# A change to a kernel

A Trainium2 kernel in raw Bass. Each change is traced through the code before it is run; then its result is given, and at the end why.

## The inputs

From the reference program:

~~~python
kernel_name = 'mk_seq_postln_d1_jaxref_r4_4f130a'
~~~

The reference program's inputs, by name, type and shape:

~~~text
L0_attn_x: float32 [4, 512, 1024]
L0_attn_wq: float32 [1024, 1024]
L0_attn_wk: float32 [1024, 256]
L0_attn_wv: float32 [1024, 256]
L0_attn_wo: float32 [1024, 1024]
L0_ffn_gate_t: int32 [3584, 1024]
L0_ffn_up_t: int32 [3584, 1024]
L0_ffn_down_t: int32 [1024, 3584]
L0_ffn_gate_s: float32 [3584]
L0_ffn_up_s: float32 [3584]
L0_ffn_down_s: float32 [1024]
~~~

## The kernel

This version passes the check below. Parts that the changes do not touch are left out, as marked.

~~~python
import collections
import itertools
from contextlib import ExitStack
import numpy as np
import concourse.bass as bass
from concourse import mybir
from concourse.alu_op_type import AluOpType as ALU
F32, F16, BF16, I32 = mybir.dt.float32, mybir.dt.float16, mybir.dt.bfloat16, mybir.dt.int32
ACT = mybir.ActivationFunctionType
P = 128
B, S, D = 4, 512, 1024
NH, NKV, HD = 32, 8, 32
REP = NH // NKV
FF = 3584
KD = D // P
NT = S // P
TILES = B * NT
HALF = 512
UH = 8
UNITS = NH // UH
NU = B * UNITS
UG = UH // REP
FC = FF // P
EPS = 1e-5
THETA = 10000.0
STK = 3 * HD
MROWS = 2
STKM = STK + MROWS
X_UP, W_UP = 2.0 ** 6, 2.0 ** 8
PROJ_DOWN = 1.0 / (X_UP * W_UP)
QK_UP = 2.0 ** 4
ATT_UP = 2.0 ** 6
OUT_DOWN = 1.0 / (ATT_UP * W_UP)
SCORE_DOWN = 1.0 / QK_UP ** 2
MAX_ONE = QK_UP ** 2
X1_UP = 2.0 ** 8
HID_BOUND = float(D) ** 2 / 2.0 ** 13
MASKED = -1.0e30
ROW_HEADS = (4, 2, 1, 1)
ROW_USES = [(i, h) for i in range(NT) for h in range(0, UH, ROW_HEADS[i])]
OUT_SLOTS = (4, 5, 7, 8, 9, 11, 12, 13, 14, 14, 15, 15)
NROW = len(ROW_USES)
KEY_HEADS = (1, 1, 2, 4)
KEY_USES = [(G, j, h) for G in range(UG) for j in reversed(range(NT)) for h in range(0, REP, KEY_HEADS[j])]
NKEY = len(KEY_USES)
SLOT = 46.0
HOP = .15
LANDS = 1.9
PAGE_MOVES, FORM_MOVES, TURN_MOVES, FORMS_MOVE = 1.85, .95, 1.31, 3.3
HELD = 1e9
PROJ_US = {"q": 2.62, "kv": 5.2, "out": 5.2}
QS = 3
NNAT = 2
FIRST = (("x", 0, 0), ("wq", 0, 0), ("wq", 0, 1), ("wkv", 0, 0), ("wkv", 0, 1), ("wkv", 0, 2), ("wkv", 0, 3), ("x", 0, 1), ("x", 0, 2), ("x", 0, 3), ("wq", 1, 0), ("wq", 1, 1))
NFIRST = len(FIRST)
PE, SC, VE, PO, SY = "PE", "ACT", "DVE", "POOL", "SP"
PASSES = 2
PT = TILES // PASSES
PAIRS = PT // 2
NF = FC // 2
ROUNDS = PASSES * NF
USES = 2 * ROUNDS
ND = 6
PLAIN = 2 * (ND - 1)
DOWN_ROUNDS = [list(range(p * NF + 2 * d, p * NF + (2 * d + 2 if d < ND - 1 else NF))) for p in range(PASSES) for d in range(ND)]
DOWN_OF = {r: q for q, rounds in enumerate(DOWN_ROUNDS) for r in rounds}
A_FORMS = {"A11": 0, "A12": 1, "S3": 2, "A22": 3, "S1": 4, "S2": 5, "S4": 6}
B_FORMS = {"B11": 0, "B21": 1, "T1": 2, "T2": 3, "B22": 4, "T3": 5, "T4": 6}
PRODUCTS = [("P", False, "A11", "B11"), ("Y", False, "A12", "B21"), ("Z", False, "S1", "T1"), ("P", True, "S2", "T2"),
            ("Z", True, "S4", "B22"), ("P", True, "S3", "T3"), ("P", True, "A22", "T4")]
NPR = len(PRODUCTS)
def bank_set(use):
    return 2 if use in (1, 3) else use % 2
PRODUCT_ORDER = [(use, i) for use in range(USES) for i in range(NPR)]
for use in range(USES - 1):
    if use != 2 * NF - 1:
        at = PRODUCT_ORDER.index((use, NPR - 1))
        PRODUCT_ORDER[at:at + 2] = reversed(PRODUCT_ORDER[at:at + 2])
PRODUCT_N = {which: n + 1 for n, which in enumerate(PRODUCT_ORDER)}
BLOCKS = [(0, 0), (0, 1), (1, 1), (1, 0)]
DOWN_PRODUCTS = [(False, "A11", "B11", (0, 0)), (False, "S1", "T1", (1, 1)), (True, "S2", "T2", (0, 1)), (True, "S4", "B22", (0, 1)),
                 (True, "S3", "T3", (1, 1)), (False, "A12", "B21", (0, 0)), (True, "A22", "T4", (1, 0))]
DOWN_B = {"B11": 0, "T3": 1, "B21": 2, "B22": 3, "T1": 4, "T2": 5, "T4": 6}
DOWN_MADE = ["T1", "T3", "T2", "T4"]
HID_FORMS = ["A11", "S3", "A22", "S1", "S2", "A12", "S4"]
HID_MADE = ["S3", "S1", "S2", "S4"]
HID_PLAIN = ["A11", "A21", "A22", "A12"]
DOWNS = [(q, m) for q in range(PASSES * ND) for m in range(PAIRS * NPR if ND <= q < PASSES * ND - 1 else 2 * PT)]
DOWN_N = {which: n for n, which in enumerate(DOWNS)}
def plain(n):
    return n < NF or n % NF >= PLAIN
def hid_forms(n):
    return HID_PLAIN if plain(n) else HID_FORMS
HID_BASE = [sum(len(hid_forms(r)) for r in range(n)) for n in range(ROUNDS + 1)]
def down_block(q, m):
    if plain(DOWN_ROUNDS[q][0]):
        return divmod(m, 2)
    pair, i = divmod(m, NPR)
    odd, half = DOWN_PRODUCTS[i][3]
    return 2 * pair + odd, half
def down_before(q, m):
    earlier = [w for w in DOWNS[:DOWN_N[q, m]] if w[0] // ND == q // ND and down_block(*w) == down_block(q, m)]
    return earlier[-1] if earlier else None
DOWN_BEFORE = {which: down_before(*which) for which in DOWNS}
DOWN_LAST = {q: (q, m) for q, m in DOWNS}
def done_with(q, i):
    return [w for w in DOWNS if w[0] == q and down_block(*w)[0] == i][-1]
def room_after(n):
    p, r = divmod(n, NF)
    if p == 0:
        return DOWN_OF[r - 4] if r > 3 else None
    return DOWN_OF[p * NF + min(r - 3, PLAIN - 1)] if r > 2 else p * ND - 1
MADE = ["B11", "B21", "B22", "T1", "T3", "T2", "T4"]
FORM_LOADS = [(p, product[3], pair) for p in range(PASSES) for product in PRODUCTS for pair in range(PAIRS)]
FLIGHT = 3
FORM_RANK = 1.4
class Waits:
    def __init__(self, engine):
        self.engine, self.passed = engine, {}
    def wait_ge(self, sem, n):
        if n > self.passed.get(id(sem), 0):
            self.passed[id(sem)] = n
            self.engine.wait_ge(sem, n)
class Plan:
    def __init__(self):
        self.pieces, self.order, self.norms = {}, {e: [] for e in (PE, SC, VE, PO, SY)}, []
    def put(self, engine, rank, us, *name, after=(), takes=None, frees=None, lands=HOP, moves=0.0):
        assert name not in self.pieces, name
        self.pieces[name] = (engine, rank, us, after, takes, frees, lands, moves)
# ... lines 130 to 140 left out
        bank, barred = collections.defaultdict(float), collections.defaultdict(list)
# ... lines 142 to 144 left out
        for _ in self.pieces:
# ... lines 146 to 180 left out
    def nth(self, engine, *kinds):
        chosen = [(k, w) for k, w in self.order[engine] if k in kinds]
        return {(k, *w): i + 1 for i, (k, w) in enumerate(chosen)}
def attention_plan(plan):
    put = plan.put
    def units(u):
        return u // UNITS, u % UNITS
# ... lines 188 to 199 left out
        at = ranks[what, b, j]
        before = n - 2 if n >= NFIRST + 2 else NFIRST - 1 if what == "wo" else -1
# ... lines 202 to 215 left out
        at = len(items) // 2
# ... lines 217 to 228 left out
    for n, (at, long, (what, w, t)) in enumerate(groups):
# ... lines 230 to 250 left out
        one = ("k" if what == "kv" else "q", w, t)
# ... lines 252 to 260 left out
        old = w - QS if one[0] == "q" else UNITS * (w - 1) - 1
# ... lines 262 to 264 left out
        b, _ = units(u)
        at = SLOT * (u - 1) - 10.0
# ... lines 267 to 282 left out
        b, _ = units(u)
        q = u * UG + G
        last, old = divmod(q - 1, UG), divmod(q - 2, UG)
        at = SLOT * (u + (m % NKEY) / NKEY)
        cols = KEY_HEADS[j] * (S - j * P)
        one = (u, G, j, h)
# ... lines 289 to 311 left out
def att_late(tile):
    return tile in (TILES - 3, TILES - 1)
def att_before(tile):
    earlier = [t for t in range(tile) if att_late(t) == att_late(tile)]
    return earlier[-1] if earlier else None
def output_done(plan, tile, end):
    put = plan.put
# ... lines 319 to 329 left out
    for form in MADE[2:] if odd else MADE[:2]:
        n = MADE.index(form)
        at = end + 7 + 2 * n
        before = (pair, MADE[n - 1]) if n else (pair - 1, MADE[-1])
# ... lines 334 to 343 left out
def stats_free(plan, n):
    return [("norm", plan.norms[n - 2])] if n > 1 else []
def normed(plan, row, after, end):
    put = plan.put
    put(VE, end, .7, "norm_stats", row, after=after + ([("norm_stats", plan.norms[-1])] if plan.norms else []))
    put(PO, end + 1, 2.0, "newton", row, after=[("norm_stats", row)])
    put(SC, end + 4, 1.1, "norm", row, after=[("newton", row)])
    plan.norms.append(row)
def use_before(use):
    return use - 2 if use > 1 and use != 5 else None
def ffn_plan(plan):
    put = plan.put
    one = 8 * .216
    start = SLOT * NU + 6.0
    outputs = [("proj", "out", TILES - 1, 1, KD - 1)]
    over = outputs + [("xF_store", p, MADE[-1]) for p in range(TILES // 2)] + [("x1_store", t) for t in range(TILES)]
    scores = [("score_k", NU - 1, *KEY_USES[-1])]
    attention = [("pv", NU - 1, UG - 1, 0), ("sums", NU - 1, UG - 1)]
    clock, use_at, down_at = start, {}, {}
    left = list(DOWNS)
    for n in range(ROUNDS):
        for w in range(2):
            use_at[2 * n + w] = clock
            clock += NPR * one
            for _ in range(4 if n < NF else 10):
                if left and DOWN_ROUNDS[left[0][0]][-1] < n:
                    down_at[left.pop(0)] = clock
                    clock += one if n < NF else one / 2
        while n % NF == NF - 1 and left and DOWN_ROUNDS[left[0][0]][-1] <= n:
            down_at[left.pop(0)] = clock
            clock += 2 * one
    def ended(use, i):
        return ("product", use // 2, use % 2, i)
    for use in range(USES):
        n, w = divmod(use, 2)
        at = use_at[use]
        for i, (_, _, _, form) in enumerate(PRODUCTS):
# ... lines 381 to 402 left out
        old = [[], [], []]
# ... lines 404 to 428 left out
        at = {form: use_at[use] + (2.8, 7.4, 8.4, 10)[k] * one + .8 for k, form in enumerate(HID_PLAIN)}
        at.update(S3=at["A21"] + 1.5, S1=at["A22"] + 1.5, S2=at["A22"] + 3, S4=at["A12"] + 1.5)
        forms, old = hid_forms(n), room_after(n)
        room = [("down", *DOWN_LAST[old])] if old is not None else []
        room += ([("acc", *DOWN_LAST[old])] if n >= NF else []) + (outputs if n > 1 else [])
        for f, form in enumerate(forms):
            k = HID_PLAIN.index(form) if form in HID_PLAIN else None
            before = [("hid_lo", n, forms[f - 1])] if f else []
            if form in HID_MADE:
# ... lines 438 to 443 left out
    for d, (q, m) in enumerate(DOWNS):
        at = down_at[q, m]
        p, part = divmod(q, ND)
        i, h = down_block(q, m)
        tile, rounds = p * PT + i, DOWN_ROUNDS[q]
        if not plain(rounds[0]):
            _, a_form, b_form, _ = DOWN_PRODUCTS[m % NPR]
            after = [("hid_lo", r, a_form) for r in rounds]
            after += [("d_form", r, b_form) if b_form in DOWN_MADE else ("d_in", r) for r in rounds]
        else:
            after = [("hid_lo", rounds[-1], HID_PLAIN[-1])]
            after += [("w_cast", 2, r, c) for r in rounds for c in range(2)] if p == 0 else [("d_in", r) for r in rounds]
        put(PE, at + 5, one * len(rounds) / (2 if plain(rounds[0]) else 4), "down", q, m, after=after + (
            [("down", *DOWNS[d - 1])] if d else [("att_scale", NU - 1, UG - 1)]) + ([("acc", *DOWNS[d - 2])] if d > 1 else []))
        room = [("acc", *DOWNS[d - 1])] if d else []
        if DOWN_BEFORE[q, m] is None:
            room += outputs if i == 0 else over
# ... lines 461 to 464 left out
            put(VE, at + one, 2.2, "acc", q, m, after=[("down", q, m), ("ds_scale", p), ("add_x1", tile)] + room + stats_free(plan, len(plan.norms)))
        if part == ND - 2 and (q, m) == done_with(q, i):
            put(PO, at + one + 1, 2.4, "scale_row", tile, after=[("acc", q, m), ("ds_scale", p)])
            put(SY, at + one, .4, "last_x1", tile, moves=PAGE_MOVES, after=over + ([("down", *DOWN_LAST[q - 1])] if p else []) + (
                [("add_x1", tile - 1)] if tile else []))
            put(VE, at + one + 5, 1.25, "add_x1", tile, after=[("scale_row", tile), ("last_x1", tile)])
        if h and part == ND - 1:
            normed(plan, TILES + tile, [("acc", q, m)], at + one + 1)
            put(SY, at + one + 8, .4, "out_store", tile, moves=PAGE_MOVES, after=[("norm", TILES + tile)])
    for p in range(PASSES):
        at = down_at[p * ND + ND - 2, 0]
        put(SY, at, .4, "ds_load", p, moves=PAGE_MOVES, after=over + ([("down", *DOWN_LAST[p * ND + ND - 3]), ("acc", *DOWN_LAST[p * ND - 1])] if p else []))
        put(VE, at + 4, 1.3, "ds_scale", p, after=[("ds_load", p), ("bound", 1)])
    pages = [(w, 0, c) for w in range(2) for c in range(2)]
    for n in range(NF):
        for w in range(2):
            pages += [(w, n + 1, c) for c in range(2) if n + 1 < NF] + [(2, n, w)]
    for i, (w, r, c) in enumerate(pages):
        use = 2 * r + w
        at = (use_at[use] - 12 if w < 2 else use_at[2 * r + 1] - 12 + c) if r else start
        put(SY, at - 6, .4, "w_load", w, r, c, moves=PAGE_MOVES, after=scores + ([("w_cast", *pages[i - 2])] if i > 1 else []))
        room = []
        if w < 2 and use > 3:
            room = [ended(use - 4, NPR - 1), ("w_store", use - 4)]
        if w == 2:
            room = outputs + ([("down", *DOWN_LAST[DOWN_OF[r - 4]]), ("d_store", r - 4)] if r > 3 else [])
        put(SC, at, 1.06, "w_cast", w, r, c, after=[("w_load", w, r, c)] + room + ([("w_cast", *pages[i - 1])] if i else []))
        if w < 2 and c == 1:
            for k in range(4):
                put(VE, at + 1 + .5 * k, .45, "w_form", use, k,
                    after=[("w_cast", w, r, 0), ("w_cast", w, r, 1)] + ([("w_form", use, k - 1)] if k else [("w_form", use - 1, 3)] if use else []))
            put(SY, at + 6, .4, "w_store", use, moves=FORMS_MOVE, after=[("w_form", use, 3)])
        if w == 2 and c == 1:
            put(SY, at + 6, .4, "d_store", r, moves=PAGE_MOVES, after=[("w_cast", w, r, 0), ("w_cast", w, r, 1)])
    for n in range(NF, ROUNDS):
        for use in range(2 * n, 2 * n + 2):
            put(SY, use_at[use] - 20, .4, "w_in", use, moves=FORMS_MOVE, after=[ended(use - 4, NPR - 1), ("w_store", use - 2 * NF)] + (
                [("w_store", use - 4)] if use - 4 < 2 * NF else []))
        at, old = use_at[2 * n + 1] - 6, room_after(n)
        put(SY, at, .4, "d_in", n, moves=PAGE_MOVES, after=[("d_store", n - NF), ("down", *DOWN_LAST[old])] + (
            [("acc", *DOWN_LAST[old])] if old == ND - 1 else []))
        if not plain(n):
            for k, form in enumerate(DOWN_MADE):
                put(VE, at + 6 + .5 * k, .45, "d_form", n, form, after=[("d_in", n)] + ([("d_form", n, DOWN_MADE[k - 1])] if k else []))
    for m, (p, form, pair) in enumerate(FORM_LOADS):
        i = [product[3] for product in PRODUCTS].index(form)
        at = SLOT * (NU - 2) + FORM_RANK * m if p == 0 else use_at[2 * NF - 1] + (i + 1) * one
# ... lines 512 to 514 left out
def block_kernel(nc, xT, x, wq, wkv, wo, gateT, upT, downT, gate_s, up_s, down_s,
                 rope, causal, identH, identB, out):
    x1_dram = nc.dram_tensor("x1_spill", [TILES, P, D], F32, kind="Internal").ap()
    att_dram = nc.dram_tensor("att_spill", [B, NT, P, 2, KD, P], F16, kind="Internal").ap()
    wF_dram = nc.dram_tensor("weight_forms_spill", [2 * NF, P, NPR * HALF], F16, kind="Internal").ap()
    wd_dram = nc.dram_tensor("w_down_spill", [NF, P, 2 * D], F16, kind="Internal").ap()
    xF_dram = nc.dram_tensor("x1_forms_spill", [TILES // 2, NPR, P, 2 * HALF], F16, kind="Internal").ap()
    plan = Plan()
    plan.put(VE, SLOT, .4, "bound", 0, after=[("proj", "q", 1, NT - 1, KD - 1)])
# ... lines 524 to 529 left out
    with ctx:
        def sem(name):
            return ctx.enter_context(nc.semaphore(name))
        def sb(where, name, shape, dt):
            return where.enter_context(nc.sbuf_tensor(name, [P, *shape], dt))
        bank = [ctx.enter_context(nc.psum_tensor(f"bank{i}", [P, HALF], F32)) for i in range(8)]
        TRANS, PV_BANK = 2, [7] * (NU * UG - 1) + [3]
# ... lines 537 to 548 left out
        A = ctx.enter_context(ExitStack())
# ... lines 550 to 578 left out
        BB = ctx.enter_context(ExitStack())
# ... lines 580 to 587 left out
        wd_f = [r[:, 2 * NPR * HALF:3 * NPR * HALF].rearrange("p (f c) -> p f c", f=NPR) for r in ring]
# ... lines 589 to 591 left out
        wd_p = [ring[i][:, at:at + 2 * D].rearrange("p (c d) -> p c d", c=2)
                for i, at in ((0, hid_end), (1, hid_end), (2, hid_end), (2, wd_end + 2 * D))]
        ds, x1_row = (ring[1][:, wd_end + 2 * D * i:wd_end + 2 * D * (i + 1)].bitcast(F32) for i in range(2))
        last = ring[2][:, wd_end:wd_end + 2 * D].bitcast(F32)
        acc = sb(BB, "acc", [PT, D], F32)
# ... lines 597 to 618 left out
        s_cast, s_wform = sem("w_cast"), sem("w_form")
        s_prod, s_copy, s_blk, s_silu, s_hid = sem("product"), sem("copied"), sem("block_sum"), sem("silu"), sem("hidden")
        s_hform, s_dform = sem("hid_form"), sem("down_form")
        s_wst, s_win = ([sem(f"weight_forms_{what}_dma{i}") for i in range(4)] for what in ("store", "load"))
        s_dst, s_din = [sem(f"w_down_store_dma{i}") for i in range(4)], [sem(f"w_down_load_dma{i}") for i in range(4)]
        s_hhi, s_hlo, s_down, s_acc = sem("hid_hi"), sem("hid_lo"), sem("down"), sem("acc")
# ... lines 625 to 632 left out
        for engine, kind in ((PO, "rope_add"), (SC, "nat_hi"), (VE, "nat_lo"), (SY, "stack")):
# ... lines 634 to 636 left out
        for engine, kind in ((SC, "split_hi"), (VE, "split_lo")):
# ... lines 638 to 641 left out
        cast_n = plan.nth(SC, "w_cast")
# ... lines 643 to 646 left out
        for engine, kind in ((VE, "x1_lo"), (SY, "xF_store")):
# ... lines 648 to 652 left out
        def row_of(tile):
            return page[tile % 2] if tile >= TILES - 2 else row[tile % 2]
        def x1_form_of(pair, form):
            even, odd = row_of(2 * pair), row_of(2 * pair + 1)
            left, right = slice(0, HALF), slice(HALF, D)
            return {"B11": even[:, left], "B21": even[:, right], "B22": odd[:, right], "T1": t1[:, :],
                    "T3": odd[:, left], "T2": t1[:, :], "T4": odd[:, left]}[form]
        def before_form(on, pair, form):
            on.wait_ge(s_norm, norm_n["norm", 2 * pair + (form not in ("B11", "B21"))])
            if form[0] == "T":
                on.wait_ge(s_x1f, form_n["x1_form", pair, form])
        def page_of(n):
            if n < NFIRST:
                return first_page[n], s_first[n], 1
            return page[n % 2][:, :], s_page[n % 2], (n - NFIRST) // 2 + 1
        def parts_of(what, b, j):
            if what == "x":
                return [xT_p[:, a, :, j * P:(j + 1) * P] for a in range(2)]
            if what == "wkv":
                return [wkv_p[:, a, 2 * j:2 * j + 2, :] for a in range(2)]
            if what == "wq":
                return [wq_p[:, a, 4 * j:4 * j + 4, b * UH * HD:(b + 1) * UH * HD] for a in range(2)]
            return [wo_p[:, a, j:j + 1, :] for a in range(2)]
        def source_of(what, b, j):
            if what == "wkv":
                return wkv[j]
            if what == "wo":
                return wo[:, j:j + 1, :]
            return (xT if what == "x" else wq)[b, j]
        def as_parts(what, page):
            return page.rearrange("p (k c) -> p k c", k={"x": KD, "wkv": 2, "wq": 4, "wo": 1}[what])
        hform_n = plan.nth(PO, "hid_form")
        dform_n = plan.nth(VE, "d_form")
        def lo_n(n, form):
            return HID_BASE[n] + hid_forms(n).index(form) + 1
        def place_of(n):
            return n % 4 if n < NF else (1, 2, 0, 3)[n % NF - PLAIN]
        def din_n(n):
            return (n - NF) // 4 + 1
        def hid_of(n, form):
            if plain(n):
                k = HID_PLAIN.index(form)
                return hid_p[place_of(n)][:, k], gate_t[:, k, :]
            made = {"S3": up_t[:, 0, :], "S1": up_t[:, 1, :], "S2": up_t[:, 2, :], "S4": up_t[:, 0, :]}
            return hid_f[n % NF % 3][:, HID_FORMS.index(form)], made[form] if form in made else gate_t[:, HID_PLAIN.index(form), :]
        def place_free(on, n):
            old = room_after(n)
            if old is not None:
                on.wait_ge(s_down, DOWN_N[DOWN_LAST[old]] + 1)
            on.wait_ge(s_last, 2 * PT * (n // NF))
        def key_n(u, G, j, h):
            return u * NKEY + KEY_USES.index((G, j, h))
        def kv_of(u, h):
            return (u % UNITS) * UG + h // REP
        PROJ_LAST_Q = max(n for w, n in proj_n.items() if w[0] != "out") + 1
        def stacked(on, r):
            for i in range(NNAT):
                on.wait_ge(s_stack[i], 16 * ((r - i) // NNAT + 1))
        def scores_over(on):
            on.wait_ge(s_proj, PROJ_LAST_Q)
            on.wait_ge(s_sk, NU * NKEY)
            stacked(on, len(rot_n) - 1)
            for n in range(MROWS):
                on.wait_ge(s_mrow[n], 16 * NU)
# ... lines 717 to 731 left out
        def projections_over(on):
            attention_over(on)
            on.wait_ge(s_proj, len(proj))
        def outputs_over(on):
            projections_over(on)
            on.wait_ge(s_lo, len(splits))
            on.wait_ge(s_xF, 16 * len(made_n))
            for i in range(2):
                on.wait_ge(s_x1[i], 8 * TILES)
                on.wait_ge(s_att[i], 16 * NU * UG)
        def tensor_program(e):
            on = Waits(e)
            def trans_free(key):
                n = trans_n[key]
                if n:
                    kind, which = trans[n - 1]
                    if kind == "max_tr":
                        on.wait_ge(s_mcopy, which[0] + 1)
                    else:
                        on.wait_ge(s_scale_att, 4 * (which[0] * UG + which[1]) + 1)
            tb = bank[TRANS][:, :].bitcast(F16)
            for kind, which in plan.order[PE]:
# ... lines 754 to 851 left out
                elif kind == "product":
# ... lines 853 to 861 left out
                    for pair in range(PAIRS):
                        on.wait_ge(s_xF_in[B_FORMS[b_form]][pair], 16 * (n // NF + 1))
                    on.wait_ge(s_exp, NU * NKEY)
                    on.wait_ge(s_max, NU * NROW)
# ... lines 866 to 872 left out
                    elif i == 0 and use:
                        on.wait_ge(s_hid if old % 2 else s_silu, 4 * (old // 2 + 1))
                    elif i == 1 and use:
                        on.wait_ge(s_copy, 3 * old + 1)
# ... lines 877 to 892 left out
                elif kind == "down":
                    q, m = which
                    n, rounds = DOWN_N[which], DOWN_ROUNDS[q]
                    to = down_bank[n % 2]
                    on.wait_ge(s_acc, n - 1)
                    on.wait_ge(s_scale_att, 4 * NU * UG)
                    if plain(rounds[0]):
                        i, h = divmod(m, 2)
                        cols = slice(h * HALF, (h + 1) * HALF)
                        on.wait_ge(s_hlo, HID_BASE[rounds[-1] + 1])
                        for r, c in itertools.product(rounds, range(2)):
                            if r < NF:
                                on.wait_ge(s_cast, cast_n["w_cast", 2, r, c])
                            else:
                                on.wait_ge(s_din[(r - NF) % 4], 16 * din_n(r))
                            k = BLOCKS.index((c, i % 2))
                            for a in range(2):
# ... lines 910 to 912 left out
                    else:
                        pair, i = divmod(m, NPR)
                        added, a_form, b_form, _ = DOWN_PRODUCTS[i]
                        for r in rounds:
                            on.wait_ge(s_hlo, lo_n(r, a_form))
                            if b_form in DOWN_MADE:
                                on.wait_ge(s_dform, dform_n["d_form", r, b_form])
                            else:
                                on.wait_ge(s_din[(r - NF) % 4], 16 * din_n(r))
                            for a in range(2):
                                t = nc.tensor.matmul(to[:, :], hid_f[r % NF % 3][:, HID_FORMS.index(a_form), a, pair * P:(pair + 1) * P],
                                                     wd_f[r % NF % 3][:, DOWN_B[b_form], :], start=not added and r == rounds[0] and a == 0,
                                                     stop=r == rounds[-1] and a == 1, skip_group_check=True)
                    t.then_inc(s_down, 1)
        def scalar_program(e):
            on = Waits(e)
# ... lines 929 to 934 left out
            for kind, which in plan.order[SC]:
# ... lines 936 to 992 left out
                elif kind == "w_cast":
                    n, (w, r, c) = w_n[which], which
                    on.wait_ge(s_wpage[n % 2], 16 * (n // 2 + 1))
                    if w < 2:
                        use = 2 * r + w
                        scores_over(on)
                        if use > 3:
                            on.wait_ge(s_prod, PRODUCT_N[use - 4, NPR - 1])
                            on.wait_ge(s_wst[use % 4], 16 * (use // 4))
                        to = w_form[:, use % 4, 2 * c:2 * c + 2, :].rearrange("p a b -> p (a b)")
                    else:
                        projections_over(on)
                        place_free(on, r)
                        on.wait_ge(s_dst[r % 4], 16 * (r // 4))
                        to = wd_p[place_of(r)][:, c, :]
                    nc.scalar.activation(to, w_page[n % 2][:, :].bitcast(I32), ACT.Copy).then_inc(s_cast, 1)
                elif kind == "copy":
                    n, w, i = which
# ... lines 1011 to 1014 left out
                    if n and plain(n - 1):
                        if w == 0:
                            on.wait_ge(s_hlo, HID_BASE[n - 1] + (1, 3, 2)[i])
                        else:
                            on.wait_ge(s_hid, 4 * (n - 1) + (1, 3, 2)[i])
                    elif n:
                        if w == 0:
# ... lines 1022 to 1026 left out
                elif kind == "silu":
# ... lines 1028 to 1032 left out
                    else:
                        on.wait_ge(s_prod, PRODUCT_N[2 * n, NPR - 1])
                        on.wait_ge(s_hlo, HID_BASE[n])
                    src = gate_t[:, k, :] if k < 3 else strassen[bank_set(2 * n)]["P"][:, :]
# ... lines 1037 to 1049 left out
        def vector_program(e):
            on = Waits(e)
            def half_stats(row, h, src):
                n = ln_n[row]
                on.wait_ge(s_norm, n - 1)
                nc.vector.bn_stats(stats[:, n % 2, h, :], src).then_inc(s_half, 1)
            for kind, which in plan.order[VE]:
# ... lines 1057 to 1079 left out
                    def tabled(m, lo, hi):
                        return tab[:, t:t + 1, 2 * kin + m, lo:hi].broadcast_to([P, UH, hi - lo])
# ... lines 1082 to 1149 left out
                elif kind == "norm_stats":
# ... lines 1151 to 1155 left out
                    on.wait_ge(s_stat, 3 * n + 1)
                    nc.vector.tensor_scalar(v, mv[:, slot, 1:2], EPS, None, ALU.add).then_inc(s_stat, 1)
                    on.wait_ge(s_stat, 3 * n + 2)
                    nc.vector.tensor_scalar(r.bitcast(I32), v.bitcast(I32), -0.5, float(0x5F3759DF),
# ... lines 1160 to 1165 left out
                elif kind == "bound":
# ... lines 1167 to 1174 left out
                    on.wait_ge(s_bound, 3)
                    nc.vector.tensor_scalar(sc[:, 5:6], sc[:, 4:5], 1e-30, None, ALU.max).then_inc(s_bound, 1)
                    on.wait_ge(s_bound, 4)
                    nc.vector.reciprocal(sc[:, 6:7], sc[:, 5:6]).then_inc(s_bound, 1)
# ... lines 1179 to 1181 left out
                elif kind == "w_form":
                    use, k = which
                    form = [w_form[:, use % 4, i, :] for i in range(NPR)]
                    for c in range(2):
                        on.wait_ge(s_cast, cast_n["w_cast", use % 2, use // 2, c])
                    on.wait_ge(s_wform, 4 * use + k)
                    to, left, right, op = ((4, 2, 3, ALU.add), (5, 4, 0, ALU.subtract), (6, 1, 5, ALU.subtract),
                                           (2, 0, 2, ALU.subtract))[k]
                    nc.vector.tensor_tensor(form[to], form[left], form[right], op).then_inc(s_wform, 1)
                elif kind == "d_form":
                    n, form = which
                    b = wd_f[n % NF % 3]
                    on.wait_ge(s_din[(n - NF) % 4], 16 * din_n(n))
                    on.wait_ge(s_dform, dform_n["d_form", n, form] - 1)
                    to, left, right, op = {"T1": (4, 1, 0, ALU.subtract), "T3": (1, 3, 1, ALU.subtract),
                                           "T2": (5, 1, 0, ALU.add), "T4": (6, 2, 5, ALU.subtract)}[form]
                    nc.vector.tensor_tensor(b[:, to, :], b[:, left, :], b[:, right, :], op).then_inc(s_dform, 1)
                elif kind == "sum":
                    n, w, k = which
# ... lines 1201 to 1205 left out
                elif kind == "hidden":
# ... lines 1207 to 1211 left out
                    else:
                        on.wait_ge(s_prod, PRODUCT_N[2 * n + 1, NPR - 1])
                    src = up_t[:, k, :] if k < 3 else strassen[bank_set(2 * n + 1)]["P"][:, :]
                    nc.vector.scalar_tensor_tensor(gate_t[:, k, :], src, su[:, ch:ch + 1], gate_t[:, k, :],
                                                   ALU.mult, ALU.mult).then_inc(s_hid, 1)
                elif kind == "hid_lo":
                    n, form = which
# ... lines 1219 to 1221 left out
                elif kind == "ds_scale":
                    on.wait_ge(s_ds_in, 16 * (which[0] + 1))
                    nc.vector.tensor_scalar(ds, ds, sc[:, 5:6], None, ALU.mult).then_inc(s_ds, 1)
                elif kind == "acc":
                    q, m = which
# ... lines 1227 to 1338 left out
        def sync_program(e):
            on = Waits(e)
            for kind, which in plan.order[SY]:
# ... lines 1342 to 1402 left out
                elif kind == "xF_load":
                    p, form, pair = which
                    i = B_FORMS[form]
                    on.wait_ge(s_xF, 16 * (made_n[p * PAIRS + pair, form] + 1))
                    on.wait_ge(s_proj, PROJ_LAST_Q)
                    if p:
# ... lines 1409 to 1413 left out
                    e.dma_start_transpose(xF[:, pair, i, :].rearrange("p (c t) -> p c t", c=KD),
                                          xF_dram[p * PAIRS + pair, i]).then_inc(s_xF_in[i][pair], 16)
                elif kind == "w_load":
                    n, (w, r, c) = w_n[which], which
                    on.wait_ge(s_cast, n - 1)
                    scores_over(on)
                    ch = 2 * r % FC + c
# ... lines 1421 to 1425 left out
                elif kind == "d_store":
                    n = which[0]
                    for c in range(2):
                        on.wait_ge(s_cast, cast_n["w_cast", 2, n, c])
                    e.dma_start(wd_dram[n], wd_p[place_of(n)].rearrange("p c d -> p (c d)")).then_inc(s_dst[n % 4], 16)
                elif kind == "w_in":
                    use = which[0]
                    on.wait_ge(s_prod, PRODUCT_N[use - 4, NPR - 1])
                    for i in range(4):
                        on.wait_ge(s_wst[i], 16 * len(range(i, min(2 * NF, use - 2 * NF + 1), 4)))
                    on.wait_ge(s_wst[use % 4], 16 * len(range(use % 4, 2 * NF, 4)))
                    e.dma_start(w_form[:, use % 4, :, :].rearrange("p f c -> p (f c)"), wF_dram[use - 2 * NF]).then_inc(s_win[use % 4], 16)
                elif kind == "d_in":
                    n = which[0]
                    place_free(on, n)
                    for i in range(4):
                        on.wait_ge(s_dst[i], 16 * len(range(i, NF, 4)))
                    to = wd_p[place_of(n)].rearrange("p c d -> p (c d)") if plain(n) else wd_f[n % NF % 3][:, 0:4, :].rearrange("p f c -> p (f c)")
                    e.dma_start(to, wd_dram[n - NF]).then_inc(s_din[(n - NF) % 4], 16)
                elif kind == "ds_load":
                    outputs_over(on)
                    if which[0]:
                        on.wait_ge(s_down, DOWN_N[DOWN_LAST[which[0] * ND + ND - 3]] + 1)
                    e.dma_start(ds, down_s.partition_broadcast(P)).then_inc(s_ds_in, 16)
                elif kind == "last_x1":
                    tile = which[0]
                    on.wait_ge(s_x1[tile % 2], 16 * (tile // 2 + 1))
                    on.wait_ge(s_added, tile)
                    outputs_over(on)
                    if tile >= PT:
                        on.wait_ge(s_down, DOWN_N[DOWN_LAST[tile // PT * ND + ND - 3]] + 1)
                    e.dma_start(x1_row, x1_dram[tile]).then_inc(s_xrow, 16)
                elif kind == "out_store":
                    tile = which[0]
                    on.wait_ge(s_norm, norm_n["norm", TILES + tile])
                    e.dma_start(out[tile], acc[:, tile % PT, :]).then_inc(s_out, 16)
            on.wait_ge(s_out, 16 * TILES)
        with nc.Block() as block:
# ... lines 1464 to 1468 left out
def rope_tables():
    freqs = (np.float32(1.0) / np.float32(THETA) ** (np.arange(0, HD, 2, dtype=np.float32) / np.float32(HD))).astype(np.float32)
    ang = np.outer(np.arange(S, dtype=np.float32), freqs).astype(np.float32).astype(np.float64)
    cos, sin = np.cos(ang), np.sin(ang)
    c, s = np.concatenate([cos, cos], 1), np.concatenate([-sin, sin], 1)
    k = PROJ_DOWN * QK_UP
    q = k / np.sqrt(HD)
    t = np.stack([c * q, s * q, c * k, s * k], 1).astype(np.float32)
    return np.ascontiguousarray(t.reshape(NT, P, 4, HD).transpose(1, 0, 2, 3))
def causal_mask():
    i = np.arange(P)
    return np.where(i[None, :] > i[:, None], MASKED, 0.0).astype(np.float32)
def kernel(**inputs):
# ... lines 1482 to 1486 left out
    def heads_split(w, n):
        return w.reshape(D, n, HD)[:, :, even_odd].reshape(D, n * HD)
    def chunked(w):
        return w.reshape(KD, P, -1).transpose(1, 0, 2)
# ... lines 1491 to 1511 left out
    args = {k: nc.dram_tensor(k, v.shape, mybir.dt.from_np(v.dtype), kind="ExternalInput").ap() for k, v in arrays.items()}
    out = nc.dram_tensor("out", [TILES, P, D], F32, kind="ExternalOutput").ap()
# ... lines 1514 to 1517 left out
~~~

## The check

Each version is built for the chip and then run in the instruction-level simulator with its race detector on. The run must end, and the outputs must be finite and agree with the reference within bounds. A version can fail by a data race, a semaphore race, a deadlock, NaN or inf, wrong values, a read of memory that it has not written, or a refusal by the build. The simulator fills memory that was never written with NaN and refuses most reads of bytes that still belong to an earlier tile. The race detector takes semaphore waits and drains, with what follows from them, as order. Queue order serves between TensorE's matmuls and transposes, except in the row-tile case below; on another engine it does not order a compute instruction's write after an earlier compute instruction's read, whatever the distance. It also counts as data races, when nothing orders them, two engines on one PSUM bank and 32-partition quadrant, reads included; two matmuls from different row tiles of one tiling mode into one bank and quadrant; and two Pool instructions in which different Q7 cores both read or both write the same 16 partitions, the cores being counted from each operand's start partition. A wait on an engine's compute instruction covers its earlier compute instructions. Most reads of SBUF or PSUM bytes last written under another tensor's name are refused, padding included.

## Change 1, to the kernel above

~~~diff
--- before.py
+++ after.py
@@ -85,10 +85,10 @@
 HID_FORMS = ["A11", "S3", "A22", "S1", "S2", "A12", "S4"]
 HID_MADE = ["S3", "S1", "S2", "S4"]
 HID_PLAIN = ["A11", "A21", "A22", "A12"]
-DOWNS = [(q, m) for q in range(PASSES * ND) for m in range(PAIRS * NPR if ND <= q < PASSES * ND - 1 else 2 * PT)]
+DOWNS = [(q, m) for q in range(PASSES * ND) for m in range(PAIRS * NPR if q % ND < ND - 1 else 2 * PT)]
 DOWN_N = {which: n for n, which in enumerate(DOWNS)}
 def plain(n):
-    return n < NF or n % NF >= PLAIN
+    return n % NF >= PLAIN
 def hid_forms(n):
     return HID_PLAIN if plain(n) else HID_FORMS
 HID_BASE = [sum(len(hid_forms(r)) for r in range(n)) for n in range(ROUNDS + 1)]
@@ -107,9 +107,11 @@
     return [w for w in DOWNS if w[0] == q and down_block(*w)[0] == i][-1]
 def room_after(n):
     p, r = divmod(n, NF)
-    if p == 0:
-        return DOWN_OF[r - 4] if r > 3 else None
-    return DOWN_OF[p * NF + min(r - 3, PLAIN - 1)] if r > 2 else p * ND - 1
+    if r > 2:
+        return DOWN_OF[p * NF + min(r - 3, PLAIN - 1)]
+    return p * ND - 1 if p else None
+def stored_before(r):
+    return [] if r < 3 else [r - 3] if r < NF - 1 else [r - 5, r - 4]
 MADE = ["B11", "B21", "B22", "T1", "T3", "T2", "T4"]
 FORM_LOADS = [(p, product[3], pair) for p in range(PASSES) for product in PRODUCTS for pair in range(PAIRS)]
 FLIGHT = 3
@@ -365,10 +367,10 @@
         for w in range(2):
             use_at[2 * n + w] = clock
             clock += NPR * one
-            for _ in range(4 if n < NF else 10):
+            for _ in range(10):
                 if left and DOWN_ROUNDS[left[0][0]][-1] < n:
                     down_at[left.pop(0)] = clock
-                    clock += one if n < NF else one / 2
+                    clock += one / 2
         while n % NF == NF - 1 and left and DOWN_ROUNDS[left[0][0]][-1] <= n:
             down_at[left.pop(0)] = clock
             clock += 2 * one
@@ -431,6 +433,7 @@
         forms, old = hid_forms(n), room_after(n)
         room = [("down", *DOWN_LAST[old])] if old is not None else []
         room += ([("acc", *DOWN_LAST[old])] if n >= NF else []) + (outputs if n > 1 else [])
+        room += [("d_store", r) for r in stored_before(n)] if n < NF else []
         for f, form in enumerate(forms):
             k = HID_PLAIN.index(form) if form in HID_PLAIN else None
             before = [("hid_lo", n, forms[f - 1])] if f else []
@@ -449,7 +452,11 @@
         if not plain(rounds[0]):
             _, a_form, b_form, _ = DOWN_PRODUCTS[m % NPR]
             after = [("hid_lo", r, a_form) for r in rounds]
-            after += [("d_form", r, b_form) if b_form in DOWN_MADE else ("d_in", r) for r in rounds]
+            if p:
+                after += [("d_in", r) for r in rounds]
+            else:
+                after += [w for r in rounds for w in (
+                    [("d_form", r, b_form)] if b_form in DOWN_MADE else [("w_cast", 2, r, int(b_form != "B11"))])]
         else:
             after = [("hid_lo", rounds[-1], HID_PLAIN[-1])]
             after += [("w_cast", 2, r, c) for r in rounds for c in range(2)] if p == 0 else [("d_in", r) for r in rounds]
@@ -465,7 +472,8 @@
             put(VE, at + one, 2.2, "acc", q, m, after=[("down", q, m), ("ds_scale", p), ("add_x1", tile)] + room + stats_free(plan, len(plan.norms)))
         if part == ND - 2 and (q, m) == done_with(q, i):
             put(PO, at + one + 1, 2.4, "scale_row", tile, after=[("acc", q, m), ("ds_scale", p)])
-            put(SY, at + one, .4, "last_x1", tile, moves=PAGE_MOVES, after=over + ([("down", *DOWN_LAST[q - 1])] if p else []) + (
+            put(SY, at + one, .4, "last_x1", tile, moves=PAGE_MOVES, after=over + [("down", *DOWN_LAST[q - 1])] + (
+                [] if p else [("d_store", PLAIN - 3)]) + (
                 [("add_x1", tile - 1)] if tile else []))
             put(VE, at + one + 5, 1.25, "add_x1", tile, after=[("scale_row", tile), ("last_x1", tile)])
         if h and part == ND - 1:
@@ -473,7 +481,8 @@
             put(SY, at + one + 8, .4, "out_store", tile, moves=PAGE_MOVES, after=[("norm", TILES + tile)])
     for p in range(PASSES):
         at = down_at[p * ND + ND - 2, 0]
-        put(SY, at, .4, "ds_load", p, moves=PAGE_MOVES, after=over + ([("down", *DOWN_LAST[p * ND + ND - 3]), ("acc", *DOWN_LAST[p * ND - 1])] if p else []))
+        put(SY, at, .4, "ds_load", p, moves=PAGE_MOVES, after=over + [("down", *DOWN_LAST[p * ND + ND - 3])] + (
+            [("acc", *DOWN_LAST[p * ND - 1])] if p else [("d_store", PLAIN - 3)]))
         put(VE, at + 4, 1.3, "ds_scale", p, after=[("ds_load", p), ("bound", 1)])
     pages = [(w, 0, c) for w in range(2) for c in range(2)]
     for n in range(NF):
@@ -487,7 +496,7 @@
         if w < 2 and use > 3:
             room = [ended(use - 4, NPR - 1), ("w_store", use - 4)]
         if w == 2:
-            room = outputs + ([("down", *DOWN_LAST[DOWN_OF[r - 4]]), ("d_store", r - 4)] if r > 3 else [])
+            room = outputs + ([("down", *DOWN_LAST[room_after(r)])] if r > 2 else []) + [("d_store", o) for o in stored_before(r)]
         put(SC, at, 1.06, "w_cast", w, r, c, after=[("w_load", w, r, c)] + room + ([("w_cast", *pages[i - 1])] if i else []))
         if w < 2 and c == 1:
             for k in range(4):
@@ -495,17 +504,19 @@
                     after=[("w_cast", w, r, 0), ("w_cast", w, r, 1)] + ([("w_form", use, k - 1)] if k else [("w_form", use - 1, 3)] if use else []))
             put(SY, at + 6, .4, "w_store", use, moves=FORMS_MOVE, after=[("w_form", use, 3)])
         if w == 2 and c == 1:
-            put(SY, at + 6, .4, "d_store", r, moves=PAGE_MOVES, after=[("w_cast", w, r, 0), ("w_cast", w, r, 1)])
+            if not plain(r):
+                for k, form in enumerate(DOWN_MADE):
+                    put(VE, at + 2 + .5 * k, .45, "d_form", r, form, after=[("w_cast", w, r, 0), ("w_cast", w, r, 1)] + (
+                        [("d_form", r, DOWN_MADE[k - 1])] if k else []))
+            put(SY, at + 6, .4, "d_store", r, moves=PAGE_MOVES if plain(r) else FORMS_MOVE / 2, after=[
+                ("w_cast", w, r, 0), ("w_cast", w, r, 1)] if plain(r) else [("d_form", r, DOWN_MADE[-1])])
     for n in range(NF, ROUNDS):
         for use in range(2 * n, 2 * n + 2):
             put(SY, use_at[use] - 20, .4, "w_in", use, moves=FORMS_MOVE, after=[ended(use - 4, NPR - 1), ("w_store", use - 2 * NF)] + (
                 [("w_store", use - 4)] if use - 4 < 2 * NF else []))
         at, old = use_at[2 * n + 1] - 6, room_after(n)
-        put(SY, at, .4, "d_in", n, moves=PAGE_MOVES, after=[("d_store", n - NF), ("down", *DOWN_LAST[old])] + (
+        put(SY, at, .4, "d_in", n, moves=PAGE_MOVES if plain(n) else FORMS_MOVE / 2, after=[("d_store", n - NF), ("down", *DOWN_LAST[old])] + (
             [("acc", *DOWN_LAST[old])] if old == ND - 1 else []))
-        if not plain(n):
-            for k, form in enumerate(DOWN_MADE):
-                put(VE, at + 6 + .5 * k, .45, "d_form", n, form, after=[("d_in", n)] + ([("d_form", n, DOWN_MADE[k - 1])] if k else []))
     for m, (p, form, pair) in enumerate(FORM_LOADS):
         i = [product[3] for product in PRODUCTS].index(form)
         at = SLOT * (NU - 2) + FORM_RANK * m if p == 0 else use_at[2 * NF - 1] + (i + 1) * one
@@ -517,7 +528,7 @@
     x1_dram = nc.dram_tensor("x1_spill", [TILES, P, D], F32, kind="Internal").ap()
     att_dram = nc.dram_tensor("att_spill", [B, NT, P, 2, KD, P], F16, kind="Internal").ap()
     wF_dram = nc.dram_tensor("weight_forms_spill", [2 * NF, P, NPR * HALF], F16, kind="Internal").ap()
-    wd_dram = nc.dram_tensor("w_down_spill", [NF, P, 2 * D], F16, kind="Internal").ap()
+    wd_dram = nc.dram_tensor("w_down_spill", [NF, P, NPR * HALF], F16, kind="Internal").ap()
     xF_dram = nc.dram_tensor("x1_forms_spill", [TILES // 2, NPR, P, 2 * HALF], F16, kind="Internal").ap()
     plan = Plan()
     plan.put(VE, SLOT, .4, "bound", 0, after=[("proj", "q", 1, NT - 1, KD - 1)])
@@ -686,7 +697,7 @@
         def lo_n(n, form):
             return HID_BASE[n] + hid_forms(n).index(form) + 1
         def place_of(n):
-            return n % 4 if n < NF else (1, 2, 0, 3)[n % NF - PLAIN]
+            return (1, 2, 0, 3)[n % NF - PLAIN]
         def din_n(n):
             return (n - NF) // 4 + 1
         def hid_of(n, form):
@@ -699,7 +710,12 @@
             old = room_after(n)
             if old is not None:
                 on.wait_ge(s_down, DOWN_N[DOWN_LAST[old]] + 1)
+            if n < NF:
+                for r in stored_before(n):
+                    down_stored(on, r)
             on.wait_ge(s_last, 2 * PT * (n // NF))
+        def down_stored(on, r):
+            on.wait_ge(s_dst[r % 4], 16 * (r // 4 + 1))
         def key_n(u, G, j, h):
             return u * NKEY + KEY_USES.index((G, j, h))
         def kv_of(u, h):
@@ -915,10 +931,12 @@
                         added, a_form, b_form, _ = DOWN_PRODUCTS[i]
                         for r in rounds:
                             on.wait_ge(s_hlo, lo_n(r, a_form))
-                            if b_form in DOWN_MADE:
+                            if r >= NF:
+                                on.wait_ge(s_din[(r - NF) % 4], 16 * din_n(r))
+                            elif b_form in DOWN_MADE:
                                 on.wait_ge(s_dform, dform_n["d_form", r, b_form])
                             else:
-                                on.wait_ge(s_din[(r - NF) % 4], 16 * din_n(r))
+                                on.wait_ge(s_cast, cast_n["w_cast", 2, r, int(b_form != "B11")])
                             for a in range(2):
                                 t = nc.tensor.matmul(to[:, :], hid_f[r % NF % 3][:, HID_FORMS.index(a_form), a, pair * P:(pair + 1) * P],
                                                      wd_f[r % NF % 3][:, DOWN_B[b_form], :], start=not added and r == rounds[0] and a == 0,
@@ -1003,8 +1021,7 @@
                     else:
                         projections_over(on)
                         place_free(on, r)
-                        on.wait_ge(s_dst[r % 4], 16 * (r // 4))
-                        to = wd_p[place_of(r)][:, c, :]
+                        to = wd_p[place_of(r)][:, c, :] if plain(r) else wd_f[r % 3][:, 2 * c:2 * c + 2, :].rearrange("p f c -> p (f c)")
                     nc.scalar.activation(to, w_page[n % 2][:, :].bitcast(I32), ACT.Copy).then_inc(s_cast, 1)
                 elif kind == "copy":
                     n, w, i = which
@@ -1190,8 +1207,9 @@
                     nc.vector.tensor_tensor(form[to], form[left], form[right], op).then_inc(s_wform, 1)
                 elif kind == "d_form":
                     n, form = which
-                    b = wd_f[n % NF % 3]
-                    on.wait_ge(s_din[(n - NF) % 4], 16 * din_n(n))
+                    b = wd_f[n % 3]
+                    for c in range(2):
+                        on.wait_ge(s_cast, cast_n["w_cast", 2, n, c])
                     on.wait_ge(s_dform, dform_n["d_form", n, form] - 1)
                     to, left, right, op = {"T1": (4, 1, 0, ALU.subtract), "T3": (1, 3, 1, ALU.subtract),
                                            "T2": (5, 1, 0, ALU.add), "T4": (6, 2, 5, ALU.subtract)}[form]
@@ -1427,7 +1445,11 @@
                     n = which[0]
                     for c in range(2):
                         on.wait_ge(s_cast, cast_n["w_cast", 2, n, c])
-                    e.dma_start(wd_dram[n], wd_p[place_of(n)].rearrange("p c d -> p (c d)")).then_inc(s_dst[n % 4], 16)
+                    if plain(n):
+                        e.dma_start(wd_dram[n, :, 0:2 * D], wd_p[place_of(n)].rearrange("p c d -> p (c d)")).then_inc(s_dst[n % 4], 16)
+                    else:
+                        on.wait_ge(s_dform, dform_n["d_form", n, DOWN_MADE[-1]])
+                        e.dma_start(wd_dram[n], wd_f[n % 3].rearrange("p f c -> p (f c)")).then_inc(s_dst[n % 4], 16)
                 elif kind == "w_in":
                     use = which[0]
                     on.wait_ge(s_prod, PRODUCT_N[use - 4, NPR - 1])
@@ -1440,20 +1462,22 @@
                     place_free(on, n)
                     for i in range(4):
                         on.wait_ge(s_dst[i], 16 * len(range(i, NF, 4)))
-                    to = wd_p[place_of(n)].rearrange("p c d -> p (c d)") if plain(n) else wd_f[n % NF % 3][:, 0:4, :].rearrange("p f c -> p (f c)")
-                    e.dma_start(to, wd_dram[n - NF]).then_inc(s_din[(n - NF) % 4], 16)
+                    if plain(n):
+                        e.dma_start(wd_p[place_of(n)].rearrange("p c d -> p (c d)"), wd_dram[n - NF, :, 0:2 * D]).then_inc(s_din[(n - NF) % 4], 16)
+                    else:
+                        e.dma_start(wd_f[n % NF % 3].rearrange("p f c -> p (f c)"), wd_dram[n - NF]).then_inc(s_din[(n - NF) % 4], 16)
                 elif kind == "ds_load":
                     outputs_over(on)
-                    if which[0]:
-                        on.wait_ge(s_down, DOWN_N[DOWN_LAST[which[0] * ND + ND - 3]] + 1)
+                    down_stored(on, PLAIN - 3)
+                    on.wait_ge(s_down, DOWN_N[DOWN_LAST[which[0] * ND + ND - 3]] + 1)
                     e.dma_start(ds, down_s.partition_broadcast(P)).then_inc(s_ds_in, 16)
                 elif kind == "last_x1":
                     tile = which[0]
                     on.wait_ge(s_x1[tile % 2], 16 * (tile // 2 + 1))
                     on.wait_ge(s_added, tile)
                     outputs_over(on)
-                    if tile >= PT:
-                        on.wait_ge(s_down, DOWN_N[DOWN_LAST[tile // PT * ND + ND - 3]] + 1)
+                    down_stored(on, PLAIN - 3)
+                    on.wait_ge(s_down, DOWN_N[DOWN_LAST[tile // PT * ND + ND - 3]] + 1)
                     e.dma_start(x1_row, x1_dram[tile]).then_inc(s_xrow, 16)
                 elif kind == "out_store":
                     tile = which[0]
~~~

### Trace

**1. Hunks in order.**
- `DOWNS` and `plain`: rounds 0–9 become Strassen rounds. Rounds 10–13 and 24–27 stay plain.
- `room_after` and the new `stored_before`: slot reuse in the 3-slot ring.
- Clock: 10 downs per use.
- Plan for `hid_hi`, `down`, `last_x1`, `ds_load`, `w_cast`, `d_form`, `d_store`: new dependencies; for `d_in`: new `moves`. `d_form` moves to pass 0.
- `wd_dram`: 2048 columns grow to 3584.
- `place_of`, `place_free`, `down_stored`: `s_dst`.
- PE `down`: waits on `s_cast`, `s_dform`, `s_din`.
- ACT cast target, DVE `d_form`, and SP `d_store`, `d_in`, `ds_load`, `last_x1`.

**2. Constants.** NF=14, PLAIN=10, ND=6. The pass-0 groups are [0,1],[2,3],[4,5],[6,7],[8,9],[10..13]. `DOWNS` has 28 entries for q%6<5 and 16 otherwise. `DOWN_N`, `DOWN_LAST`, `HID_BASE` and `lo_n` are computed from these lists, so no fixed count goes stale.

**3. Ring reuse by `w_cast` in pass 0.** The slot is r%3.
- r=3 takes slot 0. `room_after`=DOWN_OF[0]=0, and `stored_before(3)`=[0].
- r=5 takes slot 2: DOWN_OF[2]=1 and store 2.
- r=9 takes slot 0: DOWN_OF[6]=3 and store 6.
- Plain rounds use places (1,2,0,3). r=10 takes ring 1, last used by round 7: q=3, store 7. r=11 takes ring 2: q=4, store 8. r=12 takes ring 0: q=4, store 9.
- r=13 has `wd_p` in ring 2 at `wd_end + 2 * D`. Its wait is DOWN_OF[min(10,9)]=4 and stores [8,9], which covers rings 2 and 0 alike. The layout line of `hid_p` is left out, but with rings 0 and 2 both released, and ring 1 released since round 10, no place is missed.

**4. Is the removed `on.wait_ge(s_dst[r % 4], 16 * (r // 4))` still needed, so that two stores do not share a semaphore in flight?** The Trainium skill's DMA page warns that two transfers in flight on one semaphore can meet a wait together. Store 4 follows cast 4, which follows cast 3 on ACT, and cast 3 waits `s_dst[0]>=16`. Store 11 follows cast 10, which waits `s_dst[3]>=32` (stores 3 and 7). Store 12 follows cast 11, with store 8 done. Store 13 follows cast 12, with store 9 done. Each store n starts after n−4 landed, so waits such as `s_dst[0]>=48` are exact.

**5. `d_form` values.** The cast of page c fills indices 2c and 2c+1: 0=B11, 1=B12, 2=B21, 3=B22. T1 (4)=B12−B11. T3 (1)=B22−B12. T2 (5)=T3+B11=B22−T1. T4 (6)=B21−T2. Each waits for the one before through `s_dform`. B12 is consumed before it is lost, because only T1 and T3 read it. `DOWN_B` matches. B11 waits cast c=0; B21 and B22 wait c=1. Overwriting indices 1, 4, 5 and 6 of an old round is covered through the cast's `place_free`.

**6. DRAM spill.** Store r<10 waits the last form, which implies the other three, and writes 3584 columns. Loads 14–23 read 3584. Stores and loads for 10–13 and 24–27 use 0:2048. All loads wait for all `s_dst` totals. No unwritten column is read.

**7. `s_din` sharing without the DVE waits.** Load 18 shares index 0 with load 14. It waits q=6, whose matmuls waited `s_din` for 14. Load 24 (index 2) needs load 20: `room_after` gives DOWN_OF[21], the group [20,21]. Load 27 follows DOWN_OF[23], which is past load 23. Nothing else shown waits on `d_form` of n≥14.

**8. `ds` and `x1_row` in ring 1.** They overlap slot-1 forms of round 7. Both loads now wait q=3's last down and `down_stored(on, 7)`. The plan names both, so SP issues store 7 first. Round 10's plain data ends at `wd_end`, below `ds`. In pass 1, load 15 now writes all seven forms where it wrote four. `place_free(15)` waits q=5 and `s_last>=16`, the same release that the old load and its forms followed over `ds` and `x1_row`.

**9. Deadlock?** Cast (2,5,0) waits q=1, whose 28 downs run in rounds 4 and 5 (20, then 8). They need hidden data of rounds 2 and 3 and casts 2 and 3, all earlier. Each added code wait has a plan dependency: `room_after`, `stored_before`, `("d_store", PLAIN - 3)`. The list order can therefore respect them. The pattern is acyclic, since round r waits at most a group ending by r−1.

**10. Tile order in the accumulation.** In a pair, the even tile ends at product 5 and the odd at 6, so `last_x1` keeps tile order. `DOWN_BEFORE` is per pass. The body of `acc` is left out.

**11. PSUM at the first downs.** Down (0,0) used to wait `HID_BASE[2]`, all of round 1. It now waits only `lo_n(1, "A11")`. Use 3 sits in bank set 2, which with eight banks may share a down bank, and `hidden` (1,3) reads its P. Could down (0,0) write first? The plan puts it after use 4's products on PE. The last of those accumulates onto P after earlier contents were taken, for which DVE block sums of round 2 appear necessary; those come after `hidden` (1,3) on DVE. The deciding waits and bank table are left out, so this stays a risk and not a finding.

**12. Early rounds and attention's memory.** Hidden data of rounds 0 and 1 used 4096 elements of rings 0 and 1. Now it takes 7168. The plan adds `outputs` only for n>1, while the casts at those offsets wait `projections_over`. Whether elements 4096–7168 of those rings lie over live output-projection buffers depends on the omitted allocations and `hid_lo` lines. The printed lines do not show a conflict.

**13. Round 14 over store 12.** Round 12 is in place 0, under `hid_f[0]` of round 14. The former `n % 4` gave 12→0 as well, so that pairing is unchanged; its ordering is in omitted lines. Rounds 10 and 11 replace round 13 and other places under rounds 15 and 16. They are older stores than before, though their order too is not printed.

**14. Weighing.** Indices, values, spill widths, semaphore values and plan dependencies all agree. The riskiest new access is the store of `wd_f[n % 3]` against its reuse three rounds later; `for r in stored_before(n): down_stored(on, r)` closes it. Steps 11 and 12 leave a possible data race in early rounds. The forecast is a pass.

Verdict before the run: it passes the check (chance of passing: 70 in 100).

### Result

The version failed with a data race.

~~~text
PsumBankConflict: PSUM bank conflict (core 0): DVE READ(bank7) and the earlier PE WRITE(bank7) both use PSUM bank 7, partitions 0-31, and nothing orders them: the earlier instruction is PE instruction #5155 and engine DVE is only synchronized with PE instructions through #5136.
Prior Instruction I-6475 :  PE Matmult wait:S[w_cast]>=13 out=[dt.float32@bank7_set:[[512, 128], [1, 512]]] in=[dt.float16@down_forms1_set+7168:[[10752, 128], [1, 512]], dt.float16@down_forms1_set:[[10752, 128], [1, 128]]] start_tensor_calc=False stop_tensor_calc=False tile_size=(128, 128) tile_position=(0, 0) 
Current Instruction I-17155 : DVE TensorScalarPtr wait:S[product]>=29 out=[dt.float32@gate_blocks_set+1536:[[2048, 128], [1, 512]]] in=[dt.float32@bank7_set:[[512, 128], [1, 512]], dt.float32@up_scale_set+3:[[28, 128], [1, 1]], dt.float32@gate_blocks_set+1536:[[2048, 128], [1, 512]]] op0=AluOpType.mult reverse0=False op1=AluOpType.mult reverse1=False apply_transpose=False is_tensor_scalar_addr=False is_scalar_tensor_tensor=True is_tensor_tensor_scan=False negate_second_output=False  update:S[hidden]++1
~~~

## Trying a fix

Step 11's risk is the fault: PE #5155, a bank7 write, belongs to down (0, 0). DVE's `product`>=29 wait is `PRODUCT_N[3, 6]`, so its bank7 read is `hidden` (1, 3). The repair makes the first down wait for round 1's A12, in program and plan.

~~~diff
--- before.py
+++ after.py
@@ -452,5 +452,5 @@
         if not plain(rounds[0]):
             _, a_form, b_form, _ = DOWN_PRODUCTS[m % NPR]
-            after = [("hid_lo", r, a_form) for r in rounds]
+            after = [("hid_lo", r, a_form if d else "A12") for r in rounds]
             if p:
                 after += [("d_in", r) for r in rounds]
@@ -931,5 +931,5 @@
                         added, a_form, b_form, _ = DOWN_PRODUCTS[i]
                         for r in rounds:
-                            on.wait_ge(s_hlo, lo_n(r, a_form))
+                            on.wait_ge(s_hlo, lo_n(r, a_form if n else "A12"))
                             if r >= NF:
                                 on.wait_ge(s_din[(r - NF) % 4], 16 * din_n(r))
~~~

Round 1's A12 low half needs `hidden` (1, 3), so its `s_hlo` count orders that bank7 read before the down's matmuls for round 1. Round 0's matmuls come first, though, and wait only for round 0's A12; they write the same bank unless later work covers them. The plan edge prevents a circular wait. Hidden faults in ring reuse, steps 12 and 13, also remain possible. Chance of passing: 22 in 100.

The patched version passed the check.

The pass confirms that this bank was the first failure; the patched version was not run on a chip. "makes the first down wait for round 1's A12, in program" is false for the round 0 matmuls: they precede that wait in the `r` loop, so what orders them is likely a left-out wait that the plan edge moved ahead. A wait before the loop would not depend on that. The overlap with round 1's later pieces up to A12 is given up.

## Why change 1 failed

A matmul that starts a new sum in a PSUM bank must be ordered after the last read of the bank's former contents. Before the change `on.wait_ge(s_hlo, HID_BASE[rounds[-1] + 1])` gave that order, since it counted every piece of rounds 0 and 1. On a chip the Trainium skill's PSUM page has overlapping accesses of two engines to one bank and quadrant raise a collision, with wrong data; that depends on timing.

The trace in hindsight. Step 11 found the exact pair and then let it go. It claimed that use 4's last product needs P taken "for which DVE block sums of round 2 appear necessary; those come after `hidden` (1,3) on DVE". That was supposed, not traced. The printed waits reach elsewhere: if `old` is `use_before(4)`, which is 2 (the line that sets it is left out), product (4, 0) waits for `s_silu` at 8 and product (4, 1) for `s_copy` at 7, both about use 2. `bank_set(4)` is 0, while use 3 sits in set 2. The down branch itself waited only for `s_acc`, `s_scale_att`, `s_hlo` of A11 and the B form. `HID_BASE[2]` was named in the same step and should have been followed to everything that it implied.

The step's sentence "The plan puts it after use 4's products on PE" is false as well. DVE's wait covers PE only through #5136, and the down's matmul is #5155. The 18 instructions between cannot hold products (4, 1) to (4, 6), at eight matmuls each by `one = 8 * .216`.

Step 14's "Indices, values, spill widths, semaphore values and plan dependencies all agree" therefore shows nothing about this order, since of each round's hidden pieces the plan too named only A11 for the first down. The possible clash of step 12 is untouched by the patch, and the patched version passed, so it was not a fault that the check sees. That step's "the casts at those offsets wait `projections_over`" is false for the changed code: the casts of rounds 0 and 1 now write `wd_f`, which starts at 7168, so they do not touch elements 4096 to 7168.

Step 13's "They are older stores than before" is false for ring 2. With `n % 4` that ring's two `wd_p` places held rounds 10 and 11 last, and now they hold rounds 11 and 13, so round 16 comes over newer stores. Only under round 15 is the store older, round 10 in place of round 13. The patched version passed, so no fault that the check sees follows from it.

To carry over. When a change replaces a wait for a whole round by a wait for its first piece, list every access that the old wait covered, and check any PSUM bank that the consumer now writes earlier against the last reader of its former contents. Put the new wait before the first matmul that writes the bank.
